# A change to a kernel

A Trainium2 kernel in raw Bass. Each change is traced through the code before it is run; then its result is given, and at the end why.

## The inputs

From the reference program:

~~~python
kernel_name = 'mk_flamingo_gated_d1_seqx_r4_5e74d6'
~~~

The reference program's inputs, by name, type and shape:

~~~text
x: float32 [4, 512, 512]
ctx_2048: float32 [4, 512, 512]
g_xattn: float32 [1]
g_ffn: float32 [1]
L0_xattn_w: float32 [512]
L0_xattn_u: float32 [512]
L0_ffn_ln1_w: float32 [512]
L0_ffn_ln2_w: float32 [512]
L0_ffn_Wq: float32 [512, 512]
L0_ffn_Wk: float32 [512, 512]
L0_ffn_Wv: float32 [512, 512]
L0_ffn_Wo: float32 [512, 512]
L0_ffn_A: float32 [512, 16]
L0_ffn_B: float32 [16, 2048]
L0_ffn_W_in_base: float32 [2048, 512]
L0_ffn_W_up_base: float32 [2048, 512]
L0_ffn_W_down: float32 [512, 2048]
~~~

## The kernel

This version passes the check below. Parts that the changes do not touch are left out, as marked.

~~~python
from contextlib import ExitStack
import numpy as np
import concourse.bass as bass
import concourse.mybir as mybir
F32, F32R, BF16 = mybir.dt.float32, mybir.dt.float32r, mybir.dt.bfloat16
ALU, ACT, AX = mybir.AluOpType, mybir.ActivationFunctionType, mybir.AxisListType
NB, T, D = 4, 512, 512
FF, R, H = 2048, 16, 16
HD = D // H
P = 128
TB, DB = T // P, D // P
NF = FF // P
G = H // 4
VW = 32
GA = H * R + R
LN_EPS, RMS_EPS = 1e-5, 1e-6
MASKED = -1e30
SM_SCALE = float(1.0 / np.sqrt(np.float32(HD)))
MOD_SCALE = 0.1
BONUS_LOW, SHIFT_LOW = -70.0, -40.0
DGE_SCRATCH = 1024
DVE_OWN_PER_BATCH = 46
E_AT = [0, 640, 1024, 512]
S_STEPS = [[(0, 3)], [(P, 2), (0, 0)], [(0, 1)]]
ST_STEPS = [[(0, 0)], [(P, 1), (0, 3)], [(0, 2)]]
ST_E = [(0, 512), (512, 512), (1024, 256)]
STEPS = 6 * G
LAG = 8
PROJ_AT = {1: -2, 2: 3, 3: 10}
ROUND_AT = {1: (0, 2), 2: (5, 7), 3: (13, 15)}
LOW_AT = {1: (1, 2, 3, 5, 6, 7, 9, 9), 2: (11, 12, 13, 15, 16, 17, 19, 20), 3: (28, 29, 30, 31, 32, 33, 34, 35)}
NORM_LAG = LAG + 9
BASE_AT = 4
TWO_PAIRS = 17
VALUE_BANK = [6, 7, 7, 6]
VALUE_AT = {2: 2, 3: 3}
HB = [6, 7, 4, 5]
H_ORDER = [2, 3, 0, 1]
st_bank = lambda m: 0 if m >= TWO_PAIRS and m % 2 else 2
KEYS_AT, SCANS_AT, RECIP_AT = [2, 3, 5, 6], [3, 4, 6, 7], [(3, 4), (5, 5), (6, 7), (8, 8)]
Y_AT, NORM2_AT = 9, 13
def flamingo_layer(nc, x, ctxT, w4, u4, gates, ln1, ln2, wqT, wkT, wv, wo, a4, b_mod, w_gu, w_down, out):
    es = ExitStack()
    with es:
        top = [nc.sbuf_base + (-nc.sbuf_base) % 64]
        def place(name, shape, dt, at=None):
            size = int(np.prod(shape[1:])) * (2 if dt == BF16 else 4)
            size += -size % 64
            off = top[0] if at is None else at[0]
            if at is None:
                top[0] += size
            else:
                at[0] += size
                assert at[0] <= at[1], name
            return nc.alloc_sbuf_tensor_at(name, shape, dt, offset=off)
        def region(size):
            at = top[0]
            top[0] += size
            return [at, at + size]
        def sem(name):
            return es.enter_context(nc.semaphore(name))
# ... lines 62 to 85 left out
        v_aug = place("v_aug", [P, TB, H, VW], F32)
        k_st = [place(f"k_st{i}", [P, 4, T], F32R) for i in range(3)]
        base_at = region(8192)
        raw_b = place("raw_b", [5 * R, FF], F32, list(base_at))
# ... lines 90 to 104 left out
        var_epsb = place("var_epsb", [P, TB], F32)
        rstdb = place("rstdb", [P, TB], F32)
        vr = place("vr", [P, TB], F32)
        ms_eps = place("ms_eps", [P, TB], F32)
        rms = place("rms", [P, TB], F32)
        hn_scale = place("hn_scale", [P, TB], F32)
        gr = place("gr", [P, TB], F32)
        base_mul = place("base_mul", [P, TB], F32)
        base_add = place("base_add", [P, TB], F32)
        mx = place("mx", [P, TB, 4], F32)
        nmc = place("nmc", [P, TB, 8], F32)
        nmrow = place("nmrow", [8, T], F32R)
        pvs = place("pvs", [P, T], F32)
        rl = place("rl", [P, TB, 4], F32)
        pvn = place("pvn", [P, TB, 4, R], F32)
        modp = place("modp", [P, G, TB, R], F32)
        modsum = place("modsum", [P, TB, R], F32)
        modt = place("modt", [P, TB, R], F32)
        h_a = place("h_a", [P, TB, R], F32)
        t_mod = place("t_mod", [P, TB, R], F32)
        tcols = place("tcols", [P, TB, 5 * R], F32)
        t_s = place("t_s", [5 * R, T], F32R)
        wide = region(24576 + 2 * 8192)
        e_at = [wide[0] + 16384, wide[1]]
        r2 = [wide[0], wide[0] + 24576]
# ... lines 130 to 141 left out
        r1a = list(r1)
        q_st = [place(f"q_st{i}", [P, 4, T], F32R, r1a) for i in range(3)]
        e_row = [place("e_row0", [P, 4, 1280], F32, r1a), place("e_row1", [P, 4, 1280], F32, e_at)]
        vT = place("vT", [P, DB, T], F32, r1)
        kexp = [place(f"kexp{i}", [P, T], F32, r1 if i < 2 else first_at) for i in range(4)]
        kv = [place(f"kv{i}", [P, T], F32, r1 if i < 2 else first_at) for i in range(4)]
        p_run = place("p_run", [P, T + 1], F32, r1)
        q_run = place("q_run", [P, T + 1], F32, r1)
# ... lines 150 to 158 left out
        ps = es.enter_context(nc.psum_tensor("ps", [P, 8, 512], F32))
        TPB = 7
        w_ld, woa_ld, b_ld = sem("w_ld"), sem("woa_ld"), sem("b_ld")
        small_ld, v_ld = sem("small_ld"), sem("v_ld")
        x_ld = [sem(f"x_ld{i}") for i in range(TB)]
        gu_ld = [sem(f"gu_ld{i}") for i in range(2)]
        d_ld = [sem(f"d_ld{i}") for i in range(2)]
        rep_ld = [sem(f"rep_ld{i}") for i in range(G)]
        nm_ld = [sem(f"nm_ld{i}") for i in range(G)]
        base_free = sem("base_free")
        const_rdy, prep_rdy, pool_own = sem("const_rdy"), sem("prep_rdy"), sem("pool_own")
        decay_rdy, ones_rdy = sem("decay_rdy"), sem("ones_rdy")
        woa_ps, ga_ps, woa_sb, wscaled, wsplit_hi, wsplit_lo, ga_hi, ga_lo = (sem(n) for n in (
            "woa_ps", "ga_ps", "woa_sb", "wscaled", "wsplit_hi", "wsplit_lo", "ga_hi", "ga_lo"))
        stats1, rstd1, xn_rdy, xnT_ps, kt_rdy, kexp_rdy, kv_rdy, recip_rdy, yT_rdy, yT_ps, x1_rdy = (sem(n) for n in (
            "stats1", "rstd1", "xn_rdy", "xnT_ps", "kt_rdy", "kexp_rdy", "kv_rdy", "recip_rdy", "yT_rdy", "yT_ps", "x1_rdy"))
        stats2, rstd2, ms2, rms2, hn_rdy, base_rdy, hnT_ps, hn_hi, hn_lo, h_hi, h_lo = (sem(n) for n in (
            "stats2", "rstd2", "ms2", "rms2", "hn_rdy", "base_rdy", "hnT_ps", "hn_hi", "hn_lo", "h_hi", "h_lo"))
        qk_ps, qk_hi, qk_lo, va_ps, va_sb, s_ps, smax_rdy, nmc_rdy, nm_ps, nmrow_rdy = (sem(n) for n in (
            "qk_ps", "qk_hi", "qk_lo", "va_ps", "va_sb", "s_ps", "smax_rdy", "nmc_rdy", "nm_ps", "nmrow_rdy"))
        st_ps, exp_rdy, pv_ps, pvs_rdy, pvT_ps, pvT_used, modsum_rdy, modt_rdy, t_rdy, tT_ps, tT_rdy = (sem(n) for n in (
            "st_ps", "exp_rdy", "pv_ps", "pvs_rdy", "pvT_ps", "pvT_used", "modsum_rdy", "modt_rdy", "t_rdy", "tT_ps", "tT_rdy"))
        gu_hi, gu_lo, wd_hi, wd_lo, gate_ps, up_ps, down_ps, th_rdy, gsil_rdy, prod_rdy, act_hi, act_lo, mlp_ps, fin_rdy = (sem(n) for n in (
            "gu_hi", "gu_lo", "wd_hi", "wd_lo", "gate_ps", "up_ps", "down_ps", "th_rdy", "gsil_rdy", "prod_rdy", "act_hi", "act_lo", "mlp_ps", "fin_rdy"))
        dve_own = sem("dve_own")
        f32 = lambda ap: ap.bitcast(F32)
        blk = lambda i: slice(i * P, (i + 1) * P)
        quad = lambda j: slice(32 * j, 32 * j + 32)
        k_of = lambda cb, first: kexp[cb if first else cb % 2][:]
        kv_of = lambda cb, first: kv[cb if first else cb % 2][:]
        block = es.enter_context(nc.Block())
        @block.sync
        def _(sp):
            def load_x(n):
                for tb in range(TB):
                    sp.dma_start(x_sb[:, tb, :], x[bass.ds(n, 1), blk(tb), :].rearrange("o p d -> (o p) d")).then_inc(x_ld[tb], 16)
            def load_v(n):
                sp.dma_start(vT[:], ctxT[bass.ds(n, 1), :, :].rearrange("o (cb p) t -> p (o cb) t", p=P)).then_inc(v_ld, 16)
            def load_gu(f):
                sp.dma_start(raw_gu[f % 2][:], w_gu[f]).then_inc(gu_ld[f % 2], 16)
            def load_d(f):
                sp.dma_start(raw_d[f % 2][:], w_down[blk(f), :]).then_inc(d_ld[f % 2], 16)
            load_x(0)
            for dst, src in ((w_sb, w4), (u_sb, u4), (gates_sb, gates), (ln1_sb, ln1), (ln2_sb, ln2)):
                sp.dma_start(dst[:], src).then_inc(small_ld, 16)
            load_v(0)
            sp.dma_start(raw_wo[:], wo.rearrange("(ot p) j -> p ot j", p=P)).then_inc(woa_ld, 16)
            sp.dma_start(a_sb[:], a4.rearrange("(ot p) r -> p ot r", p=P)).then_inc(woa_ld, 16)
            sp.dma_start(raw_wv[:], wv.rearrange("(jt p) d -> p jt d", p=P)).then_inc(woa_ld, 16)
            sp.dma_start(raw_wq[:], wqT.rearrange("(db p) j -> p db j", p=P)).then_inc(w_ld, 16)
            sp.dma_start(raw_wk[:], wkT.rearrange("(db p) j -> p db j", p=P)).then_inc(w_ld, 16)
            sp.wait_ge(const_rdy, 2)
            for row in (0, 2 * R, 4 * R):
                sp.dma_start(raw_b[row:row + R, :], b_mod).then_inc(b_ld, 16)
            for f in range(2):
                load_gu(f)
                load_d(f)
            def batch(b, last):
                def replicate(g):
                    sp.wait_ge(qk_hi, b * 8 * G + 8 * g + 4)
                    sp.dma_start(f32(q_st[g % 3][64:96, :, :]), f32(q_st[g % 3][0:32, :, :])).then_inc(rep_ld[g], 16)
                    sp.wait_ge(qk_hi, b * 8 * G + 8 * g + 8)
                    sp.dma_start(f32(k_st[g % 3][32:64, :, :]), f32(k_st[g % 3][0:32, :, :])).then_inc(rep_ld[g], 16)
                def maxima(g):
                    sp.wait_ge(nmrow_rdy, b * G + g + 1)
                    for c in range(2):
                        sp.dma_start(f32(q_st[g % 3][96 + c:97 + c, :, :]), f32(nmrow[4 * c:4 * c + 4, :])).then_inc(nm_ld[g], 16)
                replicate(0)
                replicate(1)
                maxima(0)
                replicate(2)
                maxima(1)
                replicate(3)
                maxima(2)
                maxima(3)
                if not last:
                    sp.wait_ge(pv_ps, (b + 1) * G)
                    load_x(b + 1)
                for f in (2, 3):
                    sp.wait_ge(gu_lo, b * NF + f - 1)
                    load_gu(f)
                sp.wait_ge(wd_lo, b * NF + 1)
                load_d(2)
                if not last:
                    load_v(b + 1)
                for f in range(NF):
                    if f + 4 < NF + 2 and not (last and f + 4 >= NF):
                        sp.wait_ge(gu_lo, b * NF + f + 3)
                        load_gu((f + 4) % NF)
                    if f + 3 < NF + 2 and not (last and f + 3 >= NF):
                        sp.wait_ge(wd_lo, b * NF + f + 2)
                        load_d((f + 3) % NF)
                for tb in range(TB):
                    sp.wait_ge(fin_rdy, b * TB + tb + 1)
                    sp.dma_start(out[bass.ds(b, 1), blk(tb), :].rearrange("o p d -> (o p) d"), base[:, tb, :]).then_inc(base_free, 16)
            with sp.Fori(0, NB - 1) as b:
                batch(b, False)
            batch(NB - 1, True)
            sp.wait_ge(base_free, 64 * (NB + 1))
        @block.gpsimd
        def _(pool):
# ... lines 260 to 280 left out
            def rstd_of_x(n):
                pool.wait_ge(stats1, n + 1)
                pool.tensor_tensor(rstd[:], var_eps[:], minus_half[:], ALU.pow).then_inc(rstd1, 1)
            def weigh_values(n, cb, first=False):
                if cb == 0:
                    pool.wait_ge(v_ld, 16 * (n + 1))
                pool.wait_ge(kexp_rdy, n * DB + cb + 1)
                pool.tensor_tensor(kv_of(cb, first), k_of(cb, first), vT[:, cb, :], ALU.mult).then_inc(kv_rdy, 1)
            def product(n, cb, first=False):
                pool.wait_ge(recip_rdy, n * DB + cb + 1)
                pool.tensor_tensor(yT[:, cb, :], kv_of(cb, first), k_of(cb, first), ALU.mult).then_inc(yT_rdy, 1)
            def scales_of_x1(n):
                pool.wait_ge(stats2, n + 1)
                pool.tensor_tensor(rstdb[:], var_epsb[:], minus_half[:], ALU.pow).then_inc(rstd2, 1)
                pool.wait_ge(ms2, n + 1)
                pool.tensor_tensor(rms[:], ms_eps[:], minus_half[:], ALU.pow).then_inc(rms2, 1)
            def low_gu(b, f):
                pool.wait_ge(gu_hi, b * NF + f + 1)
                pool.tensor_tensor(gu_s[f % 2][1][:], raw_gu[f % 2][:], f32(gu_s[f % 2][0][:]), ALU.subtract).then_inc(gu_lo, 1)
            def low_d(b, f):
                pool.wait_ge(wd_hi, b * NF + f + 1)
                pool.tensor_tensor(wd_s[f % 2][1][:], raw_d[f % 2][:], f32(wd_s[f % 2][0][:]), ALU.subtract).then_inc(wd_lo, 1)
            rstd_of_x(0)
            pool.wait_ge(rstd1, 1)
            for i in range(3):
                pool.memset(f32(k_st[i][96:98, :, :]), 1.0).then_inc(ones_rdy, 1)
            pool.wait_ge(ones_rdy, 3)
            for cb in range(DB):
                weigh_values(0, cb, True)
            def low_qk(i, db):
                raw, dst = ((raw_wq, wq_s), (raw_wk, wk_s))[i]
                pool.wait_ge(wsplit_hi, DB * i + db + 1)
                pool.tensor_tensor(dst[1][:, db, :], raw[:, db, :], f32(dst[0][:, db, :]), ALU.subtract).then_inc(wsplit_lo, 1)
            product(0, 0, True)
            product(0, 1, True)
# ... lines 316 to 325 left out
            pool.wait_ge(rms2, 1)
            pool.tensor_tensor(b_s[4 * R:5 * R, :], raw_b[4 * R:5 * R, :], f32(b_s[4 * R:5 * R, :]), ALU.subtract).then_inc(base_free, 64)
            pool.wait_ge(base_free, 64)
            def batch(b, last):
                low_gu(b, 0)
                low_gu(b, 1)
                low_d(b, 0)
                for f in range(NF):
                    if f + 2 < NF:
                        low_gu(b, f + 2)
                    if f + 1 < NF:
                        low_d(b, f + 1)
                    if not last:
                        if f == 0:
                            rstd_of_x(b + 1)
                        for cb in range(DB):
                            if f == KEYS_AT[cb]:
                                weigh_values(b + 1, cb)
                            if f == RECIP_AT[cb][1]:
                                product(b + 1, cb)
                        if f == NORM2_AT:
                            scales_of_x1(b + 1)
# ... lines 348 to 351 left out
        def _(act):
# ... lines 353 to 356 left out
            def kexp_step(n, cb, first=False):
                act.wait_ge(kt_rdy, n * DB + cb + 1)
                act.activation(k_of(cb, first), k_of(cb, first), ACT.Exp, bias=shift[:, cb:cb + 1]).then_inc(kexp_rdy, 1)
# ... lines 360 to 363 left out
            for j in range(4):
                op = act.activation(woa[quad(j), :, R * j:R * j + R], ps[quad(j), 0, 0:DB * R].rearrange("p (t r) -> p t r", r=R), ACT.Copy)
            op.then_inc(woa_sb, 1)
            act.wait_ge(w_ld, 32)
            for raw in (raw_wq, raw_wk):
                for db in range(DB):
                    act.activation(raw[:, db, :], raw[:, db, :], ACT.Copy, scale=ln1_sb[:, db:db + 1]).then_inc(wscaled, 1)
            for i, (raw, dst) in enumerate(((raw_wq, wq_s), (raw_wk, wk_s))):
                for db in range(DB):
                    act.wait_ge(wscaled, DB * i + db + 1)
                    act.activation(dst[0][:, db, :], raw[:, db, :], ACT.Copy).then_inc(wsplit_hi, 1)
            act.wait_ge(b_ld, 48)
            act.activation(b_s[:], raw_b[:], ACT.Copy).then_inc(wsplit_hi, 1)
            act.wait_ge(ga_ps, 1)
            for db in range(DB):
                act.activation(ga_s[0][:, db, 0:H * R], ps[:, 2 + db // 2, 256 * (db % 2):256 * (db % 2) + 256], ACT.Copy,
                               scale=ln1_sb[:, db:db + 1])
                act.activation(ga_s[0][:, db, H * R:GA], a_sb[:, db, :], ACT.Copy, scale=ln2_sb[:, db:db + 1]).then_inc(ga_hi, 1)
            def normed(n):
                for db in range(DB):
                    act.wait_ge(hnT_ps, n * DB + db + 1)
                    act.activation(hn_s[0][:, db, :], ps[:, HB[db], :], ACT.Copy).then_inc(hn_hi, 1)
                for db in H_ORDER:
                    act.wait_ge(hn_lo, n * DB + db + 1)
                    act.activation(h_s[0][:, db, :], ps[:, HB[db], :], ACT.Copy, scale=ln2_sb[:, db:db + 1]).then_inc(h_hi, 1)
            normed(0)
            def split_gu(b, f):
                act.wait_ge(gu_ld[f % 2], (b * NF + f - f % 2) * 8 + 16)
                if f >= 2:
                    act.wait_ge(up_ps, b * NF + f - 1)
                act.activation(gu_s[f % 2][0][:], raw_gu[f % 2][:], ACT.Copy).then_inc(gu_hi, 1)
            def split_d(b, f):
                act.wait_ge(d_ld[f % 2], (b * NF + f - f % 2) * 8 + 16)
                if f >= 2:
                    act.wait_ge(down_ps, b * (NF - 1) + f - 1)
                act.activation(wd_s[f % 2][0][:], raw_d[f % 2][:], ACT.Copy).then_inc(wd_hi, 1)
            def batch(b, last):
                def make_base():
                    act.wait_ge(base_free, 64 * (b + 1))
                    for tb in range(TB):
                        op = act.activation(base[:, tb, :], x_sb[:, tb, :], ACT.Identity, scale=base_mul[:, tb:tb + 1], bias=base_add[:, tb:tb + 1])
                    op.then_inc(base_rdy, 1)
                def minus_max_rows(g):
                    act.wait_ge(nm_ps, b * G + g + 1)
                    if g >= 1:
                        act.wait_ge(nm_ld[g - 1], 32 * (b + 1))
                    act.activation(nmrow[:], ps[0:8, TPB, :], ACT.Copy).then_inc(nmrow_rdy, 1)
                def qk_round(g, i):
                    act.wait_ge(qk_ps, b * 2 * G + 2 * g + i + 1)
                    if g >= 3 and i == 0:
                        act.wait_ge(st_ps, b * STEPS + 6 * (g - 2))
                    for j in range(4):
                        act.activation((q_st, k_st)[i][g % 3][0:32, j, :], ps[quad(j), 4 + i, :], ACT.Copy).then_inc(qk_hi, 1)
                def values(tb):
                    act.wait_ge(va_ps, b * TB + tb + 1)
                    bank = VALUE_BANK[tb]
                    act.activation(v_aug[:, tb, :, 0:R], ps[:, bank, 0:H * R].rearrange("p (h r) -> p h r", r=R), ACT.Copy)
                    act.activation(h_a[:, tb, :], ps[:, bank, H * R:GA], ACT.Copy).then_inc(va_sb, 1)
                def exps(m):
                    g, s, pr = m // 6, m % 6 // 2, m % 2
                    act.wait_ge(st_ps, b * STEPS + m + 1)
                    if m == 6:
                        act.wait_ge(base_rdy, b + 1)
                    if m % 6 == 0 and g >= 2:
                        act.wait_ge(pv_ps, b * G + g - 1)
                    at, width = ST_E[s]
                    act.activation(e_row[g % 2][:, 2 * pr:2 * pr + 2, at:at + width], ps[:, st_bank(m):st_bank(m) + 2, 0:width],
                                   ACT.Exp, scale=SM_SCALE).then_inc(exp_rdy, 1)
                def weighted(g):
                    act.wait_ge(pv_ps, b * G + g + 1)
                    if g >= 1:
                        act.wait_ge(pvT_ps, b * G + g)
                    act.activation(pvs[:], ps[:, 6, :], ACT.Copy).then_inc(pvs_rdy, 1)
                qk_round(0, 0)
                qk_round(0, 1)
                values(0)
                values(1)
                for n in range(STEPS + LAG):
                    if n == BASE_AT:
                        make_base()
                    if n % 6 == 0 and 6 <= n <= STEPS:
                        minus_max_rows(n // 6 - 1)
                    m = n - LAG
                    if m >= 0:
                        exps(m)
                    for g, at in ROUND_AT.items():
                        for i in range(2):
                            if n == at[i]:
                                qk_round(g, i)
                    for tb, at in VALUE_AT.items():
                        if n == at + 1:
                            values(tb)
                    if m >= 6 and m % 6 == 0:
                        weighted(m // 6 - 1)
                    if n in (STEPS - 4, STEPS - 2):
                        split_gu(b, (n - STEPS + 4) // 2)
                weighted(G - 1)
                split_d(b, 0)
                act.wait_ge(modsum_rdy, b + 1)
                act.activation(modt[:], modsum[:], ACT.Tanh).then_inc(modt_rdy, 1)
                for f in range(NF):
# ... lines 465 to 467 left out
                    if f >= 2:
                        act.wait_ge(down_ps, b * (NF - 1) + f - 1)
                    act.activation(act_s[f % 2][0][:], prod[:], ACT.Copy).then_inc(act_hi, 1)
                    if f + 2 < NF:
                        split_gu(b, f + 2)
                    if f + 1 < NF:
                        split_d(b, f + 1)
                    if not last and f in KEYS_AT:
                        kexp_step(b + 1, KEYS_AT.index(f))
                if not last:
                    normed(b + 1)
# ... lines 479 to 482 left out
        def _(dve):
            own = {"base": 0, "n": 0}
            def mine(op):
                own["n"] += 1
                op.then_inc(dve_own, 1)
            def settled():
                dve.wait_ge(dve_own, own["base"] + own["n"])
            def moments(stats, mean, var):
                settled()
                mine(dve.tensor_tensor(half_diff[:], stats[:, :, 1], stats[:, :, 4], ALU.subtract))
                mine(dve.tensor_tensor(mean[:], stats[:, :, 1], stats[:, :, 4], ALU.add))
                mine(dve.tensor_tensor(var[:], stats[:, :, 2], stats[:, :, 5], ALU.add))
                settled()
                mine(dve.scalar_tensor_tensor(half_diff[:], half_diff[:], 0.25, half_diff[:], ALU.mult, ALU.mult))
                mine(dve.tensor_scalar(mean[:], mean[:], 0.5, None, ALU.mult))
                settled()
                mine(dve.scalar_tensor_tensor(var[:], var[:], 1.0 / D, half_diff[:], ALU.mult, ALU.add))
                settled()
            def norm1(n, first):
                for tb in range(TB):
                    dve.wait_ge(x_ld[tb], 16 * (n + 1))
                    op = dve.bn_stats(bn6[:, tb, :], x_sb[:, tb, :])
                mine(op)
                moments(bn6, mean, var)
                dve.tensor_scalar(var_eps[:], var[:], LN_EPS, None, ALU.add).then_inc(stats1, 1)
            def norm1_apply(n, first):
                dve.wait_ge(rstd1, n + 1)
                if not first:
                    dve.wait_ge(hnT_ps, n * DB)
                for tb in range(TB):
                    op = dve.tensor_scalar(norm[:, tb, :], x_sb[:, tb, :], mean[:, tb:tb + 1], rstd[:, tb:tb + 1],
                                           ALU.subtract, ALU.mult)
                op.then_inc(xn_rdy, 1)
            def keys(n, cb, first, bank=TPB):
                dve.wait_ge(xnT_ps, n * DB + cb + 1)
                if cb == 0 and not first:
                    dve.wait_ge(pv_ps, n * G)
                if cb >= 2 and not first:
                    dve.wait_ge(yT_rdy, n * DB + cb - 1)
                dve.scalar_tensor_tensor(k_of(cb, first), steps[:], neg_wp[:, cb:cb + 1], ps[:, bank, :],
                                         ALU.mult, ALU.add).then_inc(kt_rdy, 1)
            def scans(n, cb, first=False):
                if cb == 0:
                    dve.memset(p_run[:, 0:1], 0.0)
                    dve.memset(q_run[:, 0:1], 0.0)
                a = decay[:, cb:cb + 1].broadcast_to([P, T])
                dve.wait_ge(kv_rdy, n * DB + cb + 1)
                k, kv_ = k_of(cb, first), kv_of(cb, first)
                dve.tensor_tensor_scan(q_run[:, 1:T + 1], a, k, 0.0, ALU.mult, ALU.add)
                mine(dve.tensor_tensor_scan(p_run[:, 1:T + 1], a, kv_, 0.0, ALU.mult, ALU.add))
                settled()
                dve.scalar_tensor_tensor(k, q_run[:, 0:T], rho[:, cb:cb + 1], k, ALU.mult, ALU.add)
                mine(dve.scalar_tensor_tensor(kv_, p_run[:, 0:T], rho[:, cb:cb + 1], kv_, ALU.mult, ALU.add))
            def recips(n, cb, half=None, first=False):
                settled()
                at = slice(0, T) if half is None else slice(half * T // 2, (half + 1) * T // 2)
                op = dve.reciprocal(k_of(cb, first)[:, at], k_of(cb, first)[:, at])
                if half == 0:
                    mine(op)
                else:
                    op.then_inc(recip_rdy, 1)
            def residual1(n, tb, bank=TPB):
                dve.wait_ge(yT_ps, n * TB + tb + 1)
                dve.scalar_tensor_tensor(x_sb[:, tb, :], ps[:, bank, :], gate_t[:, 0:1], x_sb[:, tb, :],
                                         ALU.mult, ALU.add).then_inc(x1_rdy, 1)
                dve.wait_ge(x1_rdy, n * TB + tb + 1)
                mine(dve.bn_stats(bn6b[:, tb, :], x_sb[:, tb, :]))
            def norm2(n):
# ... lines 551 to 566 left out
                for tb in range(TB):
                    op = dve.tensor_scalar(norm[:, tb, :], x_sb[:, tb, :], meanb[:, tb:tb + 1], hn_scale[:, tb:tb + 1],
                                           ALU.subtract, ALU.mult)
                op.then_inc(hn_rdy, 1)
            norm1(0, True)
# ... lines 572 to 574 left out
            settled()
            mine(dve.tensor_tensor(bonus[:], u_sb[:], neg_wp[:], ALU.subtract))
            settled()
            mine(dve.tensor_scalar(bonus[:], bonus[:], BONUS_LOW, None, ALU.max))
# ... lines 579 to 590 left out
            for db in range(DB):
                dve.scalar_tensor_tensor(ga_s[1][:, db, 0:H * R], ps[:, 2 + db // 2, 256 * (db % 2):256 * (db % 2) + 256],
                                         ln1_sb[:, db:db + 1], f32(ga_s[0][:, db, 0:H * R]), ALU.mult, ALU.subtract)
                dve.scalar_tensor_tensor(ga_s[1][:, db, H * R:GA], a_sb[:, db, :], ln2_sb[:, db:db + 1],
                                         f32(ga_s[0][:, db, H * R:GA]), ALU.mult, ALU.subtract).then_inc(ga_lo, 1)
            for tb in range(TB):
                residual1(0, tb, 4 + tb)
            norm2(0)
            own_prologue = own["n"]
            def normed(n):
                for db in range(DB):
                    dve.wait_ge(hn_hi, n * DB + db + 1)
                    dve.tensor_tensor(hn_s[1][:, db, :], ps[:, HB[db], :], f32(hn_s[0][:, db, :]), ALU.subtract).then_inc(hn_lo, 1)
                for i, db in enumerate(H_ORDER):
                    dve.wait_ge(h_hi, n * DB + i + 1)
                    dve.scalar_tensor_tensor(h_s[1][:, db, :], ps[:, HB[db], :], ln2_sb[:, db:db + 1], f32(h_s[0][:, db, :]),
                                             ALU.mult, ALU.subtract).then_inc(h_lo, 1)
            def finish(b):
                for tb in range(TB):
                    dve.wait_ge(mlp_ps, b * TB + tb + 1)
                    dve.scalar_tensor_tensor(base[:, tb, :], ps[:, tb, :], half_gate[:], base[:, tb, :],
                                             ALU.mult, ALU.add).then_inc(fin_rdy, 1)
            normed(0)
            def batch(b, last):
                own["base"], own["n"] = own_prologue + b * DVE_OWN_PER_BATCH, 0
                def qk_low(g, i, heads=range(4)):
                    st, at = ((q_st, 32), (k_st, 64))[i]
                    for j in heads:
                        dve.wait_ge(qk_hi, b * 8 * G + 8 * g + 4 * i + j + 1)
                        op = dve.tensor_tensor(st[g % 3][at:at + 32, j, :], ps[quad(j), 4 + i, :], f32(st[g % 3][0:32, j, :]), ALU.subtract)
                    if 3 in heads:
                        op.then_inc(qk_lo, 1)
                def maxima(n):
                    g, s, pr = n // 6, n % 6 // 2, n % 2
                    if n % 6 == 0 and g >= 1:
                        dve.wait_ge(nmc_rdy, b * G + g)
                    for i in range(2):
                        j = 2 * pr + i
                        dve.wait_ge(s_ps, 2 * (b * STEPS + n) + i + 1)
                        for at, qb in S_STEPS[s]:
                            op = dve.reduce_max(mx[:, qb, j:j + 1], ps[:, i, at:at + (qb + 1) * P], AX.X)
                        op.then_inc(smax_rdy, 1)
                        for lg, at in LOW_AT.items():
                            for c in range(8):
                                if at[c] == 2 * n + i:
                                    qk_low(lg, c // 4, (c % 4,))
                def minus_max(g):
                    dve.wait_ge(smax_rdy, 2 * (b * STEPS + 6 * g + 6))
                    if g >= 1:
                        dve.wait_ge(nm_ps, b * G + g)
                    mine(dve.tensor_scalar(nmc[:, :, 0:4].bitcast(F32R), mx[:], -1.0, None, ALU.mult))
                    settled()
                    dve.scalar_tensor_tensor(nmc[:, :, 4:8], mx[:], -1.0, nmc[:, :, 0:4], ALU.mult, ALU.subtract).then_inc(nmc_rdy, 1)
                def weighted(g):
                    dve.wait_ge(pvT_ps, b * G + g + 1)
                    pvT = ps[:, TPB, :].rearrange("p (q j c) -> p q j c", q=TB, j=4)
                    mine(dve.reciprocal(rl[:], pvT[:, :, :, R]))
                    settled()
                    for qb in range(TB):
                        op = dve.tensor_tensor(pvn[:, qb, :, :], pvT[:, qb, :, 0:R], rl[:, qb, :].unsqueeze(2).broadcast_to([P, 4, R]), ALU.mult)
                    op.then_inc(pvT_used, 1)
                    dve.wait_ge(pvT_used, b * G + g + 1)
                    mine(dve.reduce_sum(modp[:, g, :, :], pvn[:].rearrange("p q j r -> p q r j"), AX.X))
                qk_low(0, 0)
                qk_low(0, 1)
                for n in range(STEPS + LAG):
                    if n < STEPS:
                        maxima(n)
                    if n % 6 == 5 and n < STEPS:
                        minus_max(n // 6)
                    if n >= NORM_LAG and (n - NORM_LAG) % 6 == 0:
                        weighted((n - NORM_LAG) // 6)
                weighted(G - 1)
                settled()
                dve.reduce_sum(modsum[:], modp[:].rearrange("p g q r -> p q r g"), AX.X).then_inc(modsum_rdy, 1)
                dve.wait_ge(modt_rdy, b + 1)
                mine(dve.scalar_tensor_tensor(t_mod[:], modt[:], MOD_SCALE, h_a[:], ALU.mult, ALU.mult))
                settled()
                dve.tensor_copy(tcols[:, :, 0:R].bitcast(F32R), t_mod[:])
                mine(dve.tensor_copy(tcols[:, :, 4 * R:5 * R].bitcast(F32R), t_mod[:]))
                settled()
                dve.tensor_tensor(tcols[:, :, 2 * R:3 * R], t_mod[:], tcols[:, :, 0:R], ALU.subtract).then_inc(t_rdy, 1)
                dve.wait_ge(tT_ps, b + 1)
                dve.tensor_copy(t_s[:], ps[0:5 * R, TPB, :]).then_inc(tT_rdy, 1)
                for f in range(NF):
# ... lines 676 to 684 left out
                    dve.wait_ge(act_hi, b * NF + f + 1)
                    dve.tensor_tensor(act_s[f % 2][1][:], prod[:], f32(act_s[f % 2][0][:]), ALU.subtract).then_inc(act_lo, 1)
                    if not last:
                        n = b + 1
# ... lines 689 to 692 left out
                        for cb in range(DB):
                            if f == RECIP_AT[cb][1] and RECIP_AT[cb][0] < f:
                                recips(n, cb, 1)
                        for cb in range(DB):
# ... lines 697 to 700 left out
                        for cb in range(DB):
                            if f == RECIP_AT[cb][0]:
                                recips(n, cb, 0 if RECIP_AT[cb][1] > f else None)
                        if f in KEYS_AT and f not in SCANS_AT:
                            keys(n, KEYS_AT.index(f), False)
                        if Y_AT <= f < Y_AT + TB:
                            residual1(n, f - Y_AT)
# ... lines 708 to 717 left out
        def _(pe):
            def split_matmul(dst, w_hi, w_lo, m_hi, m_lo, start, stop):
                pe.matmul(dst, w_hi, m_hi, start=start, stop=False)
                pe.matmul(dst, w_hi, m_lo, start=False, stop=False)
                return pe.matmul(dst, w_lo, m_hi, start=False, stop=stop)
            def keys_T(n, cb, bank=TPB, shared=True):
                pe.wait_ge(xn_rdy, n + 1)
                if cb >= 1 and shared:
                    pe.wait_ge(kt_rdy, n * DB + cb)
                for tb in range(TB):
                    op = pe.transpose(ps[:, bank, blk(tb)], norm[:, tb, blk(cb)], ident[:])
                op.then_inc(xnT_ps, 1)
            def rows_y(n, tb, bank=TPB, shared=True):
                pe.wait_ge(yT_rdy, (n + 1) * DB)
                if tb >= 1 and shared:
                    pe.wait_ge(x1_rdy, n * TB + tb)
                for cb in range(DB):
                    op = pe.transpose(ps[:, bank, blk(cb)], yT[:, cb, blk(tb)], ident[:])
                op.then_inc(yT_ps, 1)
            def normed_T(n, db):
                pe.wait_ge(hn_rdy, n + 1)
                for tb in range(TB):
                    op = pe.transpose(ps[:, HB[db], blk(tb)], norm[:, tb, blk(db)], ident[:])
                op.then_inc(hnT_ps, 1)
# ... lines 742 to 758 left out
            for db in range(DB):
                normed_T(0, db)
            pe.wait_ge(wsplit_lo, 2 * DB)
            pe.wait_ge(ones_rdy, 3)
            pe.wait_ge(const_rdy, 8)
            def batch(b, last):
                def project(g, i, dbs=range(DB)):
                    w = (wq_s, wk_s)[i]
                    if g == 0:
                        pe.wait_ge(h_lo, b * DB + i + 1)
                    elif 0 in dbs:
                        pe.wait_ge(qk_lo, b * 2 * G + 2 * (g - 1) + i + 1)
                    for db in dbs:
                        op = split_matmul(ps[:, 4 + i, :], w[0][:, db, blk(g)], w[1][:, db, blk(g)], hn_s[0][:, db, :], hn_s[1][:, db, :],
                                          db == 0, db == DB - 1)
                    if DB - 1 in dbs:
                        op.then_inc(qk_ps, 1)
                def values(tb):
                    if tb < 2:
                        pe.wait_ge(h_lo, b * DB + 2 + tb + 1)
                    else:
                        pe.wait_ge(va_sb, b * TB + 2)
                    for db in range(DB):
                        op = split_matmul(ps[:, VALUE_BANK[tb], 0:GA], hn_s[0][:, db, blk(tb)], hn_s[1][:, db, blk(tb)],
                                          ga_s[0][:, db, :], ga_s[1][:, db, :], db == 0, db == DB - 1)
                    op.then_inc(va_ps, 1)
                def scores(n):
                    g, s, pr = n // 6, n % 6 // 2, n % 2
                    if n % 6 == 0:
                        pe.wait_ge(rep_ld[g], 32 * (b + 1))
                        pe.wait_ge(qk_lo, b * 2 * G + 2 * g + 2)
                    for i in range(2):
                        j = 2 * pr + i
                        if n >= 1:
                            pe.wait_ge(smax_rdy, 2 * (b * STEPS + n) + i - 1)
                        for at, qb in S_STEPS[s]:
                            w = (qb + 1) * P
                            pe.matmul(ps[:, i, at:at + w], q_st[g % 3][0:96, j, blk(qb)], k_st[g % 3][0:96, j, 0:w], start=True, stop=False)
                            op = pe.matmul(ps[:, i, at + w - P:at + w], identb[:], mask_qk[:], start=False, stop=True)
                        op.then_inc(s_ps, 1)
                def scores_T(m):
                    g, s, pr = m // 6, m % 6 // 2, m % 2
                    if m % 6 == 0:
                        pe.wait_ge(nm_ld[g], 32 * (b + 1))
                    if m == TWO_PAIRS:
                        pe.wait_ge(smax_rdy, 2 * (b + 1) * STEPS)
                    elif m >= 1:
                        pe.wait_ge(exp_rdy, b * STEPS + (m if m < TWO_PAIRS else m - 1))
                    for at, kb in ST_STEPS[s]:
                        w = T - kb * P
                        for i in range(2):
                            pe.matmul(ps[:, st_bank(m) + i, at:at + w], k_st[g % 3][0:98, 2 * pr + i, blk(kb)],
                                      q_st[g % 3][0:98, 2 * pr + i, kb * P:T], start=True, stop=False)
                        for i in range(2):
                            op = pe.matmul(ps[:, st_bank(m) + i, at:at + P], identb[:], mask_kq[:], start=False, stop=True)
                    op.then_inc(st_ps, 1)
                def maxima_T(g):
                    pe.wait_ge(nmc_rdy, b * G + g + 1)
                    if g == 0:
                        pe.wait_ge(va_sb, b * TB + 3)
                    else:
                        pe.wait_ge(nmrow_rdy, b * G + g)
                    if g >= 2:
                        pe.wait_ge(pvT_used, b * G + g - 1)
                    for qb in range(TB):
                        op = pe.transpose(ps[0:8, TPB, blk(qb)], nmc[:, qb, :], ident[:])
                    op.then_inc(nm_ps, 1)
                def weigh(g):
                    pe.wait_ge(exp_rdy, b * STEPS + 6 * g + 6)
                    if g == 0:
                        pe.wait_ge(va_sb, (b + 1) * TB)
                    else:
                        pe.wait_ge(pvs_rdy, b * G + g)
                    for kb in range(TB):
                        w = T - kb * P
                        for j in range(4):
                            op = pe.matmul(ps[quad(j), 6, kb * P:T], v_aug[:, kb, 4 * g + j, :], e_row[g % 2][:, j, E_AT[kb]:E_AT[kb] + w],
                                           start=kb == 0, stop=kb == TB - 1)
                    op.then_inc(pv_ps, 1)
                def weighed_T(g):
                    pe.wait_ge(pvs_rdy, b * G + g + 1)
                    pe.wait_ge(nmrow_rdy, b * G + min(g + 2, G))
                    if g == G - 1:
                        pe.wait_ge(pvT_used, b * G + g)
                    for qb in range(TB):
                        op = pe.transpose(ps[:, TPB, blk(qb)], pvs[:, blk(qb)], ident[:])
                    op.then_inc(pvT_ps, 1)
                def gate(f, dbs=range(DB)):
                    if 0 in dbs:
                        if f == 0:
                            pe.wait_ge(qk_lo, (b + 1) * 2 * G)
                        elif f >= 2:
                            pe.wait_ge(prod_rdy, b * NF + f - 1)
                        pe.wait_ge(gu_lo, b * NF + f + 1)
                    for db in dbs:
                        split_matmul(ps[:, 4 + (2 * f) % 3, :], gu_s[f % 2][0][:, blk(db)], gu_s[f % 2][1][:, blk(db)],
                                     h_s[0][:, db, :], h_s[1][:, db, :], db == 0, False)
                def gate_mod(f):
                    if f == 0:
                        pe.wait_ge(base_free, 64)
                        pe.wait_ge(tT_rdy, b + 1)
                    pe.matmul(ps[:, 4 + (2 * f) % 3, :], b_s[:, blk(f)], t_s[:], start=False, stop=True).then_inc(gate_ps, 1)
                def up(f, dbs=range(DB)):
                    if f >= 1:
                        pe.wait_ge(gsil_rdy, b * NF + f)
                    for db in dbs:
                        op = split_matmul(ps[:, 4 + (2 * f + 1) % 3, :], gu_s[f % 2][0][:, D + db * P:D + (db + 1) * P],
                                          gu_s[f % 2][1][:, D + db * P:D + (db + 1) * P],
                                          h_s[0][:, db, :], h_s[1][:, db, :], db == 0, db == DB - 1)
                    if DB - 1 in dbs:
                        op.then_inc(up_ps, 1)
                def down(f):
                    pe.wait_ge(act_lo, b * NF + f + 1)
                    pe.wait_ge(wd_lo, b * NF + f + 1)
                    for tb in range(TB):
                        op = split_matmul(ps[:, tb, :], act_s[f % 2][0][:, blk(tb)], act_s[f % 2][1][:, blk(tb)],
                                          wd_s[f % 2][0][:], wd_s[f % 2][1][:], f == 0, f == NF - 1)
                        if f == NF - 1:
                            op.then_inc(mlp_ps, 1)
                    if f < NF - 1:
                        op.then_inc(down_ps, 1)
# ... lines 880 to 884 left out
                values(1)
                for n in range(min(PROJ_AT.values()), STEPS + LAG):
                    if 0 <= n < STEPS:
                        scores(n)
                    if n % 6 == 0 and 6 <= n <= STEPS:
                        maxima_T(n // 6 - 1)
                    for g, at in PROJ_AT.items():
                        if at <= n < at + 4:
                            project(g, (n - at) // 2, ((0, 1), (2, 3))[(n - at) % 2])
                    for tb, at in VALUE_AT.items():
                        if n == at:
                            values(tb)
                    m = n - LAG
                    if m == STEPS - 6:
                        gate(0)
                    if m >= 0:
# ... lines 901 to 943 left out
def kernel(x, ctx_2048, g_xattn, g_ffn, L0_xattn_w, L0_xattn_u, L0_ffn_ln1_w, L0_ffn_ln2_w, L0_ffn_Wq, L0_ffn_Wk,
# ... lines 945 to 963 left out
    args = [nc.dram_tensor(k, v.shape, F32, kind="ExternalInput").ap() for k, v in arrays.items()]
    args.append(nc.dram_tensor("out_dram", (NB, T, D), F32, kind="ExternalOutput").ap())
# ... lines 966 to 968 left out
~~~

## The check

Each version is built for the chip and then run in the instruction-level simulator with its race detector on. The run must end, and the outputs must be finite and agree with the reference within bounds. A version can fail by a data race, a semaphore race, a deadlock, NaN or inf, wrong values, a read of memory that it has not written, or a refusal by the build. The simulator fills memory that was never written with NaN and refuses most reads of bytes that still belong to an earlier tile. The race detector takes semaphore waits and drains, with what follows from them, as order. Queue order serves between TensorE's matmuls and transposes, except in the row-tile case below; on another engine it does not order a compute instruction's write after an earlier compute instruction's read, whatever the distance. It also counts as data races, when nothing orders them, two engines on one PSUM bank and 32-partition quadrant, reads included; two matmuls from different row tiles of one tiling mode into one bank and quadrant; and two Pool instructions in which different Q7 cores both read or both write the same 16 partitions, the cores being counted from each operand's start partition. A wait on an engine's compute instruction covers its earlier compute instructions. Most reads of SBUF or PSUM bytes last written under another tensor's name are refused, padding included.

## Change 1, to the kernel above

~~~diff
--- before.py
+++ after.py
@@ -27,8 +27,9 @@
 STEPS = 6 * G
 LAG = 8
 PROJ_AT = {1: -2, 2: 3, 3: 10}
+STAGE_AT = {1: (0, 2), 2: (5, 7), 3: (12, 14)}
 ROUND_AT = {1: (0, 2), 2: (5, 7), 3: (13, 15)}
-LOW_AT = {1: (1, 2, 3, 5, 6, 7, 9, 9), 2: (11, 12, 13, 15, 16, 17, 19, 20), 3: (28, 29, 30, 31, 32, 33, 34, 35)}
+LOW_AT = {1: (1, 3), 2: (6, 8), 3: (12, 14)}
 NORM_LAG = LAG + 9
 BASE_AT = 4
 TWO_PAIRS = 17
@@ -114,6 +115,8 @@
         mx = place("mx", [P, TB, 4], F32)
         nmc = place("nmc", [P, TB, 8], F32)
         nmrow = place("nmrow", [8, T], F32R)
+        qk_hi4 = place("qk_hi4", [P, T], F32R)
+        qk_lo4 = [place(f"{n}_lo4", [P, T], F32R) for n in "qk"]
         pvs = place("pvs", [P, T], F32)
         rl = place("rl", [P, TB, 4], F32)
         pvn = place("pvn", [P, TB, 4, R], F32)
@@ -174,8 +177,8 @@
             "stats1", "rstd1", "xn_rdy", "xnT_ps", "kt_rdy", "kexp_rdy", "kv_rdy", "recip_rdy", "yT_rdy", "yT_ps", "x1_rdy"))
         stats2, rstd2, ms2, rms2, hn_rdy, base_rdy, hnT_ps, hn_hi, hn_lo, h_hi, h_lo = (sem(n) for n in (
             "stats2", "rstd2", "ms2", "rms2", "hn_rdy", "base_rdy", "hnT_ps", "hn_hi", "hn_lo", "h_hi", "h_lo"))
-        qk_ps, qk_hi, qk_lo, va_ps, va_sb, s_ps, smax_rdy, nmc_rdy, nm_ps, nmrow_rdy = (sem(n) for n in (
-            "qk_ps", "qk_hi", "qk_lo", "va_ps", "va_sb", "s_ps", "smax_rdy", "nmc_rdy", "nm_ps", "nmrow_rdy"))
+        qk_ps, qk_stage, qk_hi, qk_lo, va_ps, va_sb, s_ps, smax_rdy, nmc_rdy, nm_ps, nmrow_rdy = (sem(n) for n in (
+            "qk_ps", "qk_stage", "qk_hi", "qk_lo", "va_ps", "va_sb", "s_ps", "smax_rdy", "nmc_rdy", "nm_ps", "nmrow_rdy"))
         st_ps, exp_rdy, pv_ps, pvs_rdy, pvT_ps, pvT_used, modsum_rdy, modt_rdy, t_rdy, tT_ps, tT_rdy = (sem(n) for n in (
             "st_ps", "exp_rdy", "pv_ps", "pvs_rdy", "pvT_ps", "pvT_used", "modsum_rdy", "modt_rdy", "t_rdy", "tT_ps", "tT_rdy"))
         gu_hi, gu_lo, wd_hi, wd_lo, gate_ps, up_ps, down_ps, th_rdy, gsil_rdy, prod_rdy, act_hi, act_lo, mlp_ps, fin_rdy = (sem(n) for n in (
@@ -214,21 +217,26 @@
                 load_gu(f)
                 load_d(f)
             def batch(b, last):
-                def replicate(g):
-                    sp.wait_ge(qk_hi, b * 8 * G + 8 * g + 4)
-                    sp.dma_start(f32(q_st[g % 3][64:96, :, :]), f32(q_st[g % 3][0:32, :, :])).then_inc(rep_ld[g], 16)
-                    sp.wait_ge(qk_hi, b * 8 * G + 8 * g + 8)
-                    sp.dma_start(f32(k_st[g % 3][32:64, :, :]), f32(k_st[g % 3][0:32, :, :])).then_inc(rep_ld[g], 16)
+                def stack(g):
+                    for i, (st, low, second) in enumerate(((q_st, 32, 64), (k_st, 64, 32))):
+                        if g >= 1:
+                            sp.wait_ge(qk_lo, b * 2 * G + 2 * g + i + 1)
+                            if g >= 3:
+                                sp.wait_ge(st_ps, b * STEPS + 6 * (g - 2))
+                            for j in range(4):
+                                sp.dma_start(f32(st[g % 3][low:low + 32, j, :]), f32(qk_lo4[i][quad(j), :])).then_inc(rep_ld[g], 16)
+                        sp.wait_ge(qk_hi, b * 8 * G + 8 * g + 4 * i + 4)
+                        sp.dma_start(f32(st[g % 3][second:second + 32, :, :]), f32(st[g % 3][0:32, :, :])).then_inc(rep_ld[g], 16)
                 def maxima(g):
                     sp.wait_ge(nmrow_rdy, b * G + g + 1)
                     for c in range(2):
                         sp.dma_start(f32(q_st[g % 3][96 + c:97 + c, :, :]), f32(nmrow[4 * c:4 * c + 4, :])).then_inc(nm_ld[g], 16)
-                replicate(0)
-                replicate(1)
+                stack(0)
+                stack(1)
                 maxima(0)
-                replicate(2)
+                stack(2)
                 maxima(1)
-                replicate(3)
+                stack(3)
                 maxima(2)
                 maxima(3)
                 if not last:
@@ -408,6 +416,10 @@
                     if g >= 1:
                         act.wait_ge(nm_ld[g - 1], 32 * (b + 1))
                     act.activation(nmrow[:], ps[0:8, TPB, :], ACT.Copy).then_inc(nmrow_rdy, 1)
+                def qk_stage_hi(g, i):
+                    act.wait_ge(qk_ps, b * 2 * G + 2 * g + i + 1)
+                    act.wait_ge(qk_lo, b * 2 * G + 2 * g + i)
+                    act.activation(qk_hi4[:], ps[:, 4 + i, :], ACT.Copy).then_inc(qk_stage, 1)
                 def qk_round(g, i):
                     act.wait_ge(qk_ps, b * 2 * G + 2 * g + i + 1)
                     if g >= 3 and i == 0:
@@ -446,6 +458,9 @@
                     m = n - LAG
                     if m >= 0:
                         exps(m)
+                    for g, at in STAGE_AT.items():
+                        if n in at:
+                            qk_stage_hi(g, at.index(n))
                     for g, at in ROUND_AT.items():
                         for i in range(2):
                             if n == at[i]:
@@ -613,13 +628,17 @@
             normed(0)
             def batch(b, last):
                 own["base"], own["n"] = own_prologue + b * DVE_OWN_PER_BATCH, 0
-                def qk_low(g, i, heads=range(4)):
+                def qk_low(i):
                     st, at = ((q_st, 32), (k_st, 64))[i]
-                    for j in heads:
-                        dve.wait_ge(qk_hi, b * 8 * G + 8 * g + 4 * i + j + 1)
-                        op = dve.tensor_tensor(st[g % 3][at:at + 32, j, :], ps[quad(j), 4 + i, :], f32(st[g % 3][0:32, j, :]), ALU.subtract)
-                    if 3 in heads:
-                        op.then_inc(qk_lo, 1)
+                    for j in range(4):
+                        dve.wait_ge(qk_hi, b * 8 * G + 4 * i + j + 1)
+                        op = dve.tensor_tensor(st[0][at:at + 32, j, :], ps[quad(j), 4 + i, :], f32(st[0][0:32, j, :]), ALU.subtract)
+                    op.then_inc(qk_lo, 1)
+                def qk_low4(g, i):
+                    dve.wait_ge(qk_stage, b * 2 * (G - 1) + 2 * (g - 1) + i + 1)
+                    if g >= 2:
+                        dve.wait_ge(rep_ld[g - 1], 160 * (b + 1))
+                    dve.tensor_tensor(qk_lo4[i][:], ps[:, 4 + i, :], f32(qk_hi4[:]), ALU.subtract).then_inc(qk_lo, 1)
                 def maxima(n):
                     g, s, pr = n // 6, n % 6 // 2, n % 2
                     if n % 6 == 0 and g >= 1:
@@ -630,10 +649,6 @@
                         for at, qb in S_STEPS[s]:
                             op = dve.reduce_max(mx[:, qb, j:j + 1], ps[:, i, at:at + (qb + 1) * P], AX.X)
                         op.then_inc(smax_rdy, 1)
-                        for lg, at in LOW_AT.items():
-                            for c in range(8):
-                                if at[c] == 2 * n + i:
-                                    qk_low(lg, c // 4, (c % 4,))
                 def minus_max(g):
                     dve.wait_ge(smax_rdy, 2 * (b * STEPS + 6 * g + 6))
                     if g >= 1:
@@ -651,13 +666,16 @@
                     op.then_inc(pvT_used, 1)
                     dve.wait_ge(pvT_used, b * G + g + 1)
                     mine(dve.reduce_sum(modp[:, g, :, :], pvn[:].rearrange("p q j r -> p q r j"), AX.X))
-                qk_low(0, 0)
-                qk_low(0, 1)
+                qk_low(0)
+                qk_low(1)
                 for n in range(STEPS + LAG):
                     if n < STEPS:
                         maxima(n)
                     if n % 6 == 5 and n < STEPS:
                         minus_max(n // 6)
+                    for g, at in LOW_AT.items():
+                        if n in at:
+                            qk_low4(g, at.index(n))
                     if n >= NORM_LAG and (n - NORM_LAG) % 6 == 0:
                         weighted((n - NORM_LAG) // 6)
                 weighted(G - 1)
@@ -768,6 +786,7 @@
                         pe.wait_ge(h_lo, b * DB + i + 1)
                     elif 0 in dbs:
                         pe.wait_ge(qk_lo, b * 2 * G + 2 * (g - 1) + i + 1)
+                        pe.wait_ge(qk_hi, b * 8 * G + 8 * (g - 1) + 4 * i + 4)
                     for db in dbs:
                         op = split_matmul(ps[:, 4 + i, :], w[0][:, db, blk(g)], w[1][:, db, blk(g)], hn_s[0][:, db, :], hn_s[1][:, db, :],
                                           db == 0, db == DB - 1)
@@ -785,7 +804,7 @@
                 def scores(n):
                     g, s, pr = n // 6, n % 6 // 2, n % 2
                     if n % 6 == 0:
-                        pe.wait_ge(rep_ld[g], 32 * (b + 1))
+                        pe.wait_ge(rep_ld[g], (32 if g == 0 else 160) * (b + 1))
                         pe.wait_ge(qk_lo, b * 2 * G + 2 * g + 2)
                     for i in range(2):
                         j = 2 * pr + i
@@ -846,7 +865,7 @@
                 def gate(f, dbs=range(DB)):
                     if 0 in dbs:
                         if f == 0:
-                            pe.wait_ge(qk_lo, (b + 1) * 2 * G)
+                            pe.wait_ge(qk_hi, (b + 1) * 8 * G)
                         elif f >= 2:
                             pe.wait_ge(prod_rdy, b * NF + f - 1)
                         pe.wait_ge(gu_lo, b * NF + f + 1)
~~~

### Trace

1. Hunks in order.
- Constants: `STAGE_AT` added; `LOW_AT` becomes loop trips `{1: (1, 3), 2: (6, 8), 3: (12, 14)}`.
- SBUF: `qk_hi4`, `qk_lo4[0]`, `qk_lo4[1]`, each [128, 512] F32R, 2048 bytes per partition.
- Semaphore `qk_stage` added.
- SP: `replicate` becomes `stack`; for g >= 1, four DMAs per operand carry low quadrants from `qk_lo4[i]` into `q_st`/`k_st`, then the hi copy. `rep_ld[g]` gains 160 per batch for g >= 1, 32 for g = 0.
- ACT: `qk_stage_hi` reads all of bank 4+i into `qk_hi4`, placed before the `ROUND_AT` loop.
- DVE: `qk_low(i)` serves g = 0 only; `qk_low4(g, i)` reads bank 4+i and `qk_hi4` and writes `qk_lo4[i]`. The calls inside `maxima` go; new ones follow `minus_max`.
- PE: `project` adds a `qk_hi` wait; `scores` waits for 32 or 160; `gate(0)` waits `qk_hi` instead of `qk_lo`.

2. Space and operands. Growth is 6144 bytes per partition. Many `place` lines are left out, so no total can be formed. The ACT copy is PSUM to SBUF, and the DVE subtract has one PSUM and one SBUF input, both starting at partition 0. The Trainium skill's PSUM page limits a VectorE instruction to one PSUM tensor input, which this keeps. The DMAs are SBUF to SBUF with partitions in dim 0. All are legal.

3. Who writes the new bytes before they are read? `qk_hi4` is written by `qk_stage_hi`, and DVE waits `qk_stage >= 6b + 2(g-1) + i + 1`: 1 for (1,0), 2 for (1,1), 6 for (3,1), 24 for the last of b = 3. Each stage call increments once, six per batch, so the counts agree. `qk_lo4[i]` is written before `qk_lo` increments, and `stack` waits `qk_lo >= 8b + 2g + i + 1`: 3 for (1,0), 8 for (3,1). Both reads follow their writes.

4. Can `qk_hi4` be overwritten while DVE still reads it? `act.wait_ge(qk_lo, b * 2 * G + 2 * g + i)` gives 2 at (1,0), 3 at (1,1), 4 at (2,0). That is every earlier low. For stage (1,1) it includes `qk_low4(1, 0)`, the previous reader. Closed by that wait.

5. Can `qk_lo4[i]` be overwritten while a DMA reads it? For g >= 2, DVE waits `rep_ld[g-1] >= 160(b+1)`; ten DMAs of 16 make exactly 160, the full count. For g = 1 of b >= 1, the earlier readers signalled `rep_ld[3]`; PE waited for it in `scores(18)` of b-1, before the `qk_ps` that the new stage waits on. This is ordered.

6. Slot reuse of the low rows. At g = 3, SP waits `st_ps >= 24b + 6`, that is m = 5. PE issues scores 0 to 5 before it, so the slot 0 readers are covered. Other groups reuse a slot across batches, behind PE work of the new batch that their `qk_lo` value implies. Closed.

7. Reuse of banks 4 and 5 by PE. `project(2, 0)` waits `qk_lo >= 3` and `qk_hi >= 12`: both the DVE read for (1,0) and the four ACT copies are finished. `project(1, 1)` waits `qk_lo >= 2`, `qk_hi >= 8`. `gate(0)` waits `qk_hi >= 32`; the DVE reads of g = 3 are behind `rep_ld[3]`, waited at `scores(18)`. PE writes are ordered against both readers.

8. Are the two readers ordered against each other? For g = 1, i = 0, ACT at n = 0 runs:
`act.activation(qk_hi4[:], ps[:, 4 + i, :], ACT.Copy).then_inc(qk_stage, 1)`
and then, on the same trip because `ROUND_AT[1] = (0, 2)`, `qk_round(1, 0)` with four copies
`ps[quad(j), 4 + i, :]`, after waiting only `qk_ps >= 3`. DVE at n = 1 runs `qk_low4(1, 0)`, reading `ps[:, 4, :]` after `qk_stage >= 1`. That increment precedes the four round copies, so it does not cover them.

9. Does something indirect order them? In the direction round then low: before `qk_low4(1, 0)` DVE ran `maxima(0)` and `maxima(1)`, waiting `s_ps` up to 4. PE's `scores(0)` needs `rep_ld[0] >= 32`, hence `qk_hi >= 8`, and `qk_lo >= 2`; `project(1, 1)` at n = 0 needs `qk_hi >= 8`. None needs 9 to 12, the increments of round (1,0). In the direction low then round: `qk_round(1, 0)` has no `qk_lo` wait, and the stage just before it waits only for 2, while this low makes 3. `exps` has not begun, since n - 8 < 0. No edge exists either way. The removed `qk_low` waited `qk_hi >= ... + j + 1` before each quadrant read; for g >= 1 that order went with it.

10. Consequence. ACT and DVE both read bank 4, quadrants 0 to 3, unordered. The PSUM page states that ScalarE-read with VectorE-read on one bank and quadrant raises `PSUM_COLLISION`, same bytes or not, and the check counts reads. The same holds on bank 5 for (1,1), ACT n = 2 against DVE n = 3, and for (2,0), where stage and round share n = 5.

11. Could a deadlock come before this? SP order is `stack(0)`, `stack(1)`, `maxima(0)`, `stack(2)`, `maxima(1)`, `stack(3)`. `stack(1)` needs `qk_hi >= 16` (ACT n = 2) and `qk_lo >= 4` (DVE n = 3); `scores(6)` then gets 160. DVE n = 6 needs stage (2,0), ACT n = 5, whose projection ends at PE n = 4. `maxima(1)` needs the ACT n = 12 row copy, fed by `maxima_T(1)` at PE n = 12 and `minus_max(1)` at DVE n = 11. Stage (3,0) at ACT n = 12 follows `exps(4)`, needing the scores_T of m = 4. DVE has run `maxima(11)` by then, enough for PE's `scores(12)`. Round (3,0) at n = 13 needs `st_ps >= 6`, which needs `exps(4)`. No cycle appears on the printed lines; part of the PE loop is left out.

12. Weighing. Counts, buffer reuse and values hold; the growth of 6 KiB cannot be summed. The definite fault is the pair of unordered PSUM reads, first met in batch 0 at `qk_round(1, 0)` against `qk_low4(1, 0)` on bank 4. The race detector should report it as a data race.

Verdict before the run: it fails with a data race (chance of passing: 4 in 100).

### Result

The version failed with a data race.

~~~text
PsumBankConflict: PSUM bank conflict (core 0): DVE READ(ps) and the earlier Activation READ(ps) both use PSUM bank 4, partitions 0-31, and nothing orders them: the earlier instruction is Activation instruction #58 and engine DVE is only synchronized with Activation instructions through #57.
Prior Instruction I-973 : ACT Activation wait:S[qk_ps]>=R[Activation_tmp_967] out=[dt.float32r@q_st1_138_set:[[2048, 32], [1, 512]]] in=[dt.float32@ps_set+2048:[[4096, 32], [1, 512]], 0, 1, 0] func=ActivationFunctionType.Copy  update:S[qk_hi]++1
Current Instruction I-2019 : DVE TensorTensor wait:S[qk_stage]>=R[DVE_tmp_2016] out=[dt.float32r@q_lo4_110_set:[[512, 128], [1, 512]]] in=[dt.float32@ps_set+2048:[[4096, 128], [1, 512]], dt.float32@qk_hi4_109_set:[[512, 128], [1, 512]]] op=AluOpType.subtract  update:S[qk_lo]++1
~~~

## Trying a fix

Steps 8 to 10 found it. Activation #58, the `qk_hi` copy into `q_st1`, is the first round copy of (1, 0); the DVE subtract waits on `qk_stage` and is synchronized only through #57, the staging copy. Both read bank 4, partitions 0-31.

~~~diff
--- before.py
+++ after.py
@@ -422,4 +422,6 @@
                     act.activation(qk_hi4[:], ps[:, 4 + i, :], ACT.Copy).then_inc(qk_stage, 1)
                 def qk_round(g, i):
+                    if g >= 1:
+                        act.wait_ge(qk_lo, b * 2 * G + 2 * g + i + 1)
                     act.wait_ge(qk_ps, b * 2 * G + 2 * g + i + 1)
                     if g >= 3 and i == 0:
~~~

Each round with g >= 1 now follows its own `qk_low4` read, on banks 4 and 5; group 0 keeps its old order. The risk is a deadlock: ACT trips 0, 2, 5, 7, 13, 15 wait for DVE trips 1, 3, 6, 8, 12, 14. The scores these need do not depend on the blocked rounds: `scores(6)` needs only group 1, and `scores_T` starts at trip 8. Left-out PE lines and a hidden second fault remain possible. Chance of passing: 85 in 100.

The patched version passed the check.

The pass confirms that the added `qk_lo` wait orders every group's round copies behind its `qk_low4` read, and that no deadlock or second fault follows in the simulator; the patched version was not run on a chip. The patch cures the fault. It gives up the overlap of round copies with that read, for g >= 1. The forecast is wrong that the scores needed do not depend on the blocked rounds: `scores(6)` needs both rounds of group 1 through `rep_ld[1]`, and `scores(12)` needs those of group 2 through `rep_ld[2]`. No cycle comes of it, because these rounds wait only for lows at DVE trips 1 and 3, before `maxima(6)`, and 6 and 8, before `maxima(12)`. No further place to mend shows.

## Why change 1 failed

The deciding rule is the check's, also stated by the Trainium skill's PSUM page: two engines on one bank and quadrant conflict, reads included. Before the change, `qk_low` waited `qk_hi >= ... + j + 1` before reading each quadrant. A chip is exposed too: the page measured ScalarE-read with VectorE-read raising `PSUM_COLLISION`, with mostly wrong data, when the reads overlap.

The trace in hindsight. The verdict before the run was right. Steps 8 and 9 decided it: step 8 found that the `qk_stage` increment comes before the round copies, and step 9 tested both directions for another edge.

Recounted: `rep_ld` 10 × 16 = 160, `qk_stage` 6 and 24, `qk_lo` 3 and 8, `qk_hi` 8 to 12, `s_ps` 4.

Step 10's further pairs, (1,1) on bank 5 and (2,0) on bank 4, were not run to a report, but follow from the same lines; the one added wait covers them as well. Step 11 calls `maxima(11)` enough for `scores(12)`; that holds for the `smax_rdy` wait alone, since `scores(12)` also waits for `rep_ld[2]` and `qk_lo >= 6`. The step rested partly on left-out PE lines; the patched version's run ended with the changed schedule and one more wait, so no deadlock was hidden there. Both versions built, which settles step 2's open space sum. The patched version passed, so the check finds no fault in the changed version that the added wait does not also remove.

To carry over. Every two accesses by different engines to one PSUM bank and quadrant need an order, even when both only read. A wait on the first of two copies does not cover the second, so check each access against each access of the other engine; between two reads either direction of order will do.
